# A change to a kernel

A Trainium2 kernel in raw Bass. Each change is traced through the code before it is run; then its result is given, and at the end why.

## The inputs

From the reference program:

~~~python
kernel_name = 'mk_gnn_resnorm_d4_gnn_r16_126f6d'
~~~

The reference program's inputs, by name, type and shape:

~~~text
x: float32 [6250, 128]
src: int32 [100000]
dst: int32 [100000]
L0_gnn_Wq: float32 [128, 128]
L0_gnn_Wk: float32 [128, 128]
L0_gnn_Wv: float32 [128, 128]
L0_gnn_Wo: float32 [128, 128]
L0_gnn_bo: float32 [128]
L0_gnn_W1: float32 [256, 128]
L0_gnn_b1: float32 [256]
L0_gnn_W2: float32 [128, 256]
L0_gnn_b2: float32 [128]
L0_gnn_bn1_w: float32 [128]
L0_gnn_bn1_b: float32 [128]
L0_gnn_bn2_w: float32 [128]
L0_gnn_bn2_b: float32 [128]
L1_gnn_Wq: float32 [128, 128]
L1_gnn_bq: float32 [128]
L1_gnn_Wk: float32 [128, 128]
L1_gnn_bk: float32 [128]
L1_gnn_Wv: float32 [128, 128]
L1_gnn_bv: float32 [128]
L1_gnn_Wskip: float32 [128, 128]
L1_gnn_bskip: float32 [128]
L1_gnn_Wbeta: float32 [384, 1]
L2_gnn_W1: float32 [128, 100]
L2_gnn_b1: float32 [100]
L2_gnn_W2: float32 [100, 100]
L2_gnn_b2: float32 [100]
L2_gnn_W3: float32 [100, 100]
L2_gnn_b3: float32 [100]
L2_gnn_W4: float32 [100, 128]
L2_gnn_b4: float32 [128]
L3_gnn_W1a: float32 [128, 256]
L3_gnn_b1a: float32 [256]
L3_gnn_W1b: float32 [256, 256]
L3_gnn_b1b: float32 [256]
L3_gnn_W2a: float32 [256, 256]
L3_gnn_b2a: float32 [256]
L3_gnn_W2b: float32 [256, 128]
L3_gnn_b2b: float32 [128]
~~~

## The kernel

This version passes the check below. Parts that the changes do not touch are left out, as marked.

~~~python
from contextlib import ExitStack
import concourse.bass as bass
from concourse import mybir
P = 128
NODES, EDGES, D = 6250, 100000, 128
BLOCKS = -(-NODES // P)
LAST = NODES - (BLOCKS - 1) * P
TILES = -(-EDGES // P)
GB = 7
GROUPS = BLOCKS // GB
GN = GB * P
HALF = 4
RINGS = 8
UNROLL = 2 * HALF
TURNS = -(-(TILES + BLOCKS - 1) // UNROLL)
STEPS = TURNS * UNROLL
ROWS = -(-TILES // P)
COLS = ROWS * P
assert BLOCKS == GROUPS * GB and STEPS + HALF <= COLS
NO_DST = 16384
BIG = 1e30
H0, C0 = 8, D // 8
H1, C1 = 4, D // 4
HID = 100
A0 = D + H0 + 1
A1 = D + H1
SC = COLS * H1
BANKS = 8
TRIOS = -(-BLOCKS // 3)
# ... lines 30 to 35 stand in the diff
BF16 = mybir.dt.bfloat16
F32R = mybir.dt.float32r
U8 = mybir.dt.uint8
U16 = mybir.dt.uint16
F16 = mybir.dt.float16
ALU = mybir.AluOpType
ACT = mybir.ActivationFunctionType
AX = mybir.AxisListType
ds = bass.ds
WIN = 8
WINDOWS = BLOCKS * P // WIN
SLOTS = P // WIN
WIDE = BLOCKS * WIN
WTURNS = -(-(TILES + WINDOWS - 1) // UNROLL)
WSTEPS = WTURNS * UNROLL
assert WTURNS % 2 == 0
WCOLS = 1664
assert WSTEPS + 2 < WCOLS and WCOLS % 4 == 0 and WCOLS // 4 <= 512 and SLOTS % 2 == 0
RING = 16
WGROUPS = WSTEPS // HALF
AT_GROUPS = TURNS
SC_TURN = 2 * RINGS
SC_PAIRS = 2 * TURNS // SC_TURN // 2
# ... lines 59 to 61 left out
assert (2 * SC_PAIRS + 1) * SC_TURN == 2 * TURNS and AT_GROUPS % 4 == 0 and WGROUPS % 4 == 0 and SC_TURN_GROUPS % 2 == 0 and SC_LEFT == 2
# ... lines 63 to 74 left out
class Memory:
    def __init__(self, nc, ctx):
# ... lines 77 to 79 left out
        self.column, at = {}, 0
        for name, n in COLUMNS:
            self.column[name] = col[:, at:at + n]
# ... lines 83 to 99 left out
        self.ps = ctx.enter_context(nc.psum_tensor("ps", [P, 8 * 512], F32))
        self.big = sb("big", BLOCKS * A0 + BLOCKS * D)[:, :]
    def shared(self, nc, ctx, tag=""):
# ... lines 103 to 134 left out
        self.hit, self.hitT = (split(both[:, k * UNROLL * P:(k + 1) * UNROLL * P], 2, HALF, P) for k in range(2))
        self.prod = take(HALF * D)
        self.msg = split(take(2 * HALF * A0), 2, HALF, A0)
# ... lines 138 to 152 left out
        after = rows[:, 0:n], rows[:, n:2 * n], pair[:, 0:n], self.stage_c[:, 0:n]
        self.ring4 = ([ring[:, k * n:(k + 1) * n] for k in range(4)] + list(after))[:RINGS]
        self.beta_of_sum, self.beta_of_skip = rows[:, 2 * n - 2 * D:2 * n - D], rows[:, 2 * n - D:2 * n]
        assert 2 * GN <= 2 * n - 2 * D and HALF * A1 <= n - 2 * D
# ... lines 157 to 159 left out
        half = 2 * HALF * P
        self.hit16 = split(hits[:, 0:half].bitcast(BF16), 4, P, HALF)
        self.local16 = hits[:, half:half + COLS // 2].bitcast(F16)
        self.ident16 = hits[:, half + COLS // 2:half + COLS // 2 + P // 2].bitcast(BF16)
# ... lines 164 to 176 left out
        self.w, at = {}, 0
# ... lines 178 to 182 left out
        self.spread, at = {}, 0
# ... lines 184 to 189 left out
    def bank(self, k, n=512):
        return self.ps[:, 512 * k:512 * k + n]
class Counting:
    def __init__(self, nc, ctx):
# ... lines 194 to 199 left out
        self.tables = sb("count_tables", WCOLS, I32)
# ... lines 201 to 211 left out
    def load_to(self, engine, regs, c):
        engine.load(regs[:HALF], self.tables[0:1, ds(c * HALF, HALF)])
    def load_of(self, engine, regs, c):
        engine.load(regs[HALF:], self.tables[32:33, ds(c * HALF, HALF)])
    def at(self, engine, regs):
        at = [engine.snap(r, min_val=0, max_val=RING * WIDE // 2) for r in regs]
# ... lines 218 to 225 left out
def count_place(dve, ct, c, r, first=0, last=WIDE):
# ... lines 227 to 232 left out
def count_stored(dve, ct, c, r):
    if isinstance(c, int):
# ... lines 235 to 254 left out
def count_store(sp, ct, regs, adj, c, r):
    sp.load(regs[:HALF], ct.tables[64:65, ds(c * HALF, HALF)])
    sp.load(regs[HALF:], ct.tables[96:97, ds(c * HALF, HALF)])
    for k in range(0, HALF, 2):
        slot = sp.snap(regs[k], min_val=0, max_val=RING * WIDE)
        to_block = sp.snap(regs[k + 1], min_val=0, max_val=(ADJ_BLOCKS - 1) * P)
        to_part = sp.snap(regs[HALF + k], min_val=0, max_val=(SLOTS - 2) * WIDE)
# ... lines 262 to 286 left out
def load_blocks(engine, regs, m, first):
    engine.load(regs, m.block[0:1, ds(first, HALF)])
    return [engine.snap(r, min_val=0, max_val=BLOCKS - 1) for r in regs]
def wait(engine, sem, n):
    if not (isinstance(n, int) and n <= 0):
        engine.wait_ge(sem, n)
def registers(nc, engine, name, n=HALF):
    return [engine.alloc_register(f"{name}{k}") for k in range(n)]
def plan(nc, m, t, again=False):
    with Phase(nc, "plan2" if again else "plan", "rows_in params_in made conv ranked compared counted stepped based "
# ... lines 297 to 333 left out
        def _(dve):
# ... lines 335 to 366 left out
            dve.tensor_scalar(block_of, block_of, -float(P), None, ALU.mult).then_inc(based, 1)
            dve.tensor_tensor(m.rows.rearrange("p a b -> p (a b)")[:, 0:COLS], ramp, tile_of, ALU.subtract).then_inc(based, 1)
            dve.wait_ge(based, 3)
            dve.tensor_scalar(m.block[:, :], m.rows.rearrange("p a b -> p (a b)")[:, 0:COLS], float(BLOCKS - 1),
# ... lines 371 to 393 left out
def gathers(pool, m, table, f, idx_copied, issued, free, gathered):
    with pool.Fori(0, TURNS) as i:
# ... lines 396 to 404 left out
def gathers4(pool, m, table, free, gathered, before):
    for j in range(2 * TURNS):
# ... lines 407 to 418 left out
        mm = pe.matmul(bank[:, k * P:(k + 1) * P], m.hit16[:, r, :, k], m.ident16, start=True, stop=True)
    return mm
def hits(dve, m, h, first):
    return dve.tensor_tensor(m.hit[:, h], copies(m.number[:, :], 1, HALF),
                             copies(m.local[:, ds(first, HALF)], 2, P), ALU.is_equal)
def sum_rows(nc, m, tag, table, f, sums, width):
    with Phase(nc, tag, "idx_copied issued free used added hit_ready", m.gathered) as (
            block, idx_copied, issued, free, used, added, hit_ready, *gathered):
        before = m.gathered_before
        m.gathered_before += 16 * TURNS
# ... lines 429 to 432 left out
        def _(pe):
            pe.sem_inc(free, 2)
            with pe.Fori(0, TURNS) as i:
                for h in range(2):
                    pe.wait_ge(hit_ready, 2 * i + h + 1)
                    for k in range(HALF):
# ... lines 439 to 441 left out
                        pe.matmul(m.bank(slot, f), m.hit[:, h, k, :], m.rows[:, slot, 0:f],
# ... lines 443 to 446 left out
        def _(dve):
            regs = registers(nc, dve, tag)
            dve.sem_inc(added, UNROLL)
            with dve.Fori(0, TURNS) as i:
# ... lines 451 to 460 left out
def attend(nc, m, ct, adj, table):
    with Phase(nc, "at0", "used added hit_ready turned copied q_ready multiplied "
               "reduced clipped weights_ready weighted ones_in narrowed converted", m.gathered4) as (
            block, used, added, hit_ready, turned, copied, q_ready, multiplied,
            reduced, clipped, weights_ready, weighted, ones_in, narrowed, converted, *gathered):
        before = m.gathered4_before
        m.gathered4_before += 64 * (2 * TURNS // RINGS)
# ... lines 468 to 470 left out
        def _(sp):
            regs = registers(nc, sp, "at0sp", 2 * HALF)
# ... lines 473 to 483 left out
        def _(pe):
            regs = registers(nc, pe, "at0pe")
            def products(j, r):
# ... lines 487 to 489 left out
                for k in range(HALF):
                    mm = pe.matmul(summed(k), m.hit[:, r % 2, k, :], m.msg[:, r % 2, k, :], start=True, stop=True)
# ... lines 492 to 503 left out
            def half(c, j, r):
                at = load_blocks(pe, regs, m, (j + 2) * HALF)
                for k in (0, 1) if r % 2 == 0 else (2, 3):
                    count_product(pe, m, ct, c, r // 2, k, 2 + k % 2, 2)
                turn(j + 2, (r + 2) % 4)
                products(j, r)
                queries(j + 2, r % 2, at)
# ... lines 511 to 515 left out
            for j in range(4):
                half(j // 2, j, j)
            with pe.Fori(1, TURNS // 2) as i:
                for r in range(4):
                    half(2 * i + r // 2, 4 * i + r, r)
        @block.scalar
        def _(act):
# ... lines 523 to 526 left out
            def convert(j, r):
                act.wait_ge(hit_ready, j + 1)
                wait(act, used, j * HALF)
                act.activation(m.hit[:, r % 2], m.hit16[:, r].rearrange("p n k -> p k n"), ACT.Copy).then_inc(converted, 1)
            def exps(j, h):
                act.wait_ge(clipped, j + 1)
                wait(act, used, j * HALF)
                act.activation(m.msg[:, h, :, D:D + H0], raw[:, h].rearrange("p (k n) -> p k n", k=HALF),
                               ACT.Exp, scale=float(C0) ** -0.5).then_inc(weights_ready, 1)
# ... lines 536 to 546 left out
            with act.Fori(1, TURNS // 2) as i:
# ... lines 548 to 553 left out
        def _(dve):
            regs = registers(nc, dve, "at0dve")
            dve.memset(m.msg[:, :, :, D + H0:A0], 1.0).then_inc(ones_in, 1)
            dve.memset(m.eps[:, :], 1e-5).then_inc(ones_in, 1)
            dve.sem_inc(added, HALF)
            count_regs = [registers(nc, dve, f"at0ct{k}", 2 * HALF) for k in range(2)]
# ... lines 560 to 562 left out
            def half(i, j, h, r, c, first=False):
# ... lines 564 to 599 left out
                lim = 5.0 * float(C0) ** 0.5
# ... lines 601 to 606 left out
                dve.wait_ge(weights_ready, j + 1)
                dve.tensor_tensor(m.msg[:, h, :, 0:D].rearrange("p k (n c) -> p k n c", c=C0),
                                  rows[:, :, D:2 * D].rearrange("p k (n c) -> p k n c", c=C0),
                                  copies(m.msg[:, h, :, D:D + H0], 3, C0), ALU.mult).then_inc(weighted, 1)
# ... lines 611 to 616 left out
            half(0, 0, 0, 0, 0, True)
            for j in range(1, RINGS):
                half(0, j, j % 2, j, j // 2)
            with dve.Fori(1, 2 * TURNS // RINGS) as i:
                for r in range(RINGS):
                    half(i, RINGS * i + r, r % 2, r, RINGS // 2 * i + r // 2)
# ... lines 623 to 626 left out
            at = load_blocks(dve, regs, m, (2 * TURNS - 1) * HALF)
            for k in range(HALF):
                to = m.sums[:, ds(at[k] * A0, A0)]
                dve.wait_ge(used, (2 * TURNS + 1) * HALF)
                dve.wait_ge(added, 2 * TURNS * HALF + k)
                dve.tensor_tensor(to, to, summed(k), ALU.add).then_inc(added, 1)
def score(nc, m, ct, adj, table, edge_values):
    with Phase(nc, "sc1", "free hit_ready turned copied q_ready multiplied reduced "
               + " ".join(f"kept{r}" for r in range(RINGS)), m.gathered4) as (
            block, free, hit_ready, turned, copied, q_ready, multiplied, reduced, *kept_gathered):
        before = m.gathered4_before
        m.gathered4_before += 64 * (2 * TURNS // RINGS)
# ... lines 639 to 643 left out
        def unrolled(engine, half):
            for r in range(SC_TURN):
                half(r, r, r // RINGS, [(AT_GROUPS + p, p) for p in places_of(r)])
            with engine.Fori(0, SC_PAIRS) as i:
                for r in range(2 * SC_TURN):
                    half(SC_TURN + 2 * SC_TURN * i + r, r, 2 + 4 * i + r // RINGS,
# ... lines 650 to 654 left out
        def _(sp):
            regs = registers(nc, sp, "sc1sp", 2 * HALF)
            def keep(j, r, filled, groups):
                q = r % RINGS
                first = isinstance(j, int) and j == 0
# ... lines 660 to 670 left out
            sp.wait_ge(kept[RINGS - 1], 16 * (2 * TURNS // RINGS))
# ... lines 672 to 676 left out
        def _(pe):
            regs = registers(nc, pe, "sc1pe")
# ... lines 679 to 689 left out
            def half(j, r, filled, groups):
                at = load_blocks(pe, regs, m, (j + 1) * HALF)
                for n, (c, p) in enumerate(groups):
                    for k in range(HALF):
                        count_product(pe, m, ct, c, p, k, k, HALF)
                    if n == 0:
                        turn(j + 2, (r + 2) % 4)
                queries(j + 1, (r + 1) % 2, at)
# ... lines 698 to 700 left out
            unrolled(pe, half)
# ... lines 702 to 705 left out
        def _(act):
# ... lines 707 to 710 left out
            def half(j, r, filled, groups):
                for n, (c, p) in enumerate(groups):
                    for k in range(HALF):
                        count_move(act, m, ct, c, p, k, k)
                    if n == 0:
                        copy(j + 2, r % 2)
            copy(0, 0)
            copy(1, 1)
            unrolled(act, half)
# ... lines 720 to 723 left out
        def _(dve):
            prod = m.prod[:, :].rearrange("p (k n) -> p k n", k=HALF)
            sets = [registers(nc, dve, f"sc1ct{k}", 2 * HALF) for k in range(2)]
            def half(j, r, filled, groups):
                first = isinstance(j, int) and j == 0
                q = r % RINGS
                for n, (c, p) in enumerate(groups):
                    real = n > 0 or not first
                    following = sets[p % 2]
                    if real:
                        to, of = ct.at(dve, sets[(p + 1) % 2])
                        count_stored(dve, ct, c - 1, p + 3)
                    def count(k):
                        if real:
                            count_add(dve, ct, c - 1, p + 3, k, to, of)
                    count_lo(dve, ct, c + 1, p + 1)
                    count(0)
                    count_place(dve, ct, c + 1, p + 1).then_inc(ct.hot, 1)
                    ct.load_to(dve, following, c)
                    count(1)
                    if n:
                        ct.load_of(dve, following, c)
                        count(2)
                        count(3)
                        continue
                    wait(dve, turned, j - 1)
                    hits16(dve, m, ct, (r + 2) % 4, (j + 2) * HALF).then_inc(hit_ready, 1)
                    ct.load_of(dve, following, c)
                    count(2)
                    dve.wait_ge(q_ready, j + 1)
                    dve.wait_ge(gathered[q], before + 64 * filled + 64)
                    wait(dve, reduced, j)
                    dve.tensor_tensor(prod, m.ring4[q].rearrange("p (k n) -> p k n", k=HALF)[:, :, 0:D],
                                      m.bank(6 + r % 2).rearrange("p (k n) -> p k n", k=HALF), ALU.mult).then_inc(multiplied, 1)
                    count(3)
                    dve.wait_ge(multiplied, j + 1)
                    dve.tensor_reduce(m.score[:, ds(j * HALF * H1, HALF * H1)],
                                      m.prod[:, :].rearrange("p (n c) -> p n c", c=C1), AX.X, ALU.add).then_inc(reduced, 1)
            hits16(dve, m, ct, 0, 0).then_inc(hit_ready, 1)
            hits16(dve, m, ct, 1, HALF).then_inc(hit_ready, 1)
            unrolled(dve, half)
            for c in range(tail[0] - 1, WGROUPS):
                if c + 1 == tail[1]:
                    count_hot(dve, ct, tail[1], tail[1])
                if c in tail:
                    ct.load_to(dve, sets[c % 2], c)
                    ct.load_of(dve, sets[c % 2], c)
                to, of = ct.at(dve, sets[c % 2])
                count_stored(dve, ct, c, c)
                for k in range(HALF):
                    count_add(dve, ct, c, c, k, to, of)
            dve.memset(m.score[:, STEPS * H1:SC], 0.0).then_inc(reduced, 1)
def places_of_blocks(dve, m, ct, vec):
    count = 0
    def then(op):
        nonlocal count
        count += 1
        op.then_inc(vec, 1)
        dve.wait_ge(vec, count)
    row = lambda t, size, first=0: t[0:1, first:first + size]
    block_f, bank_f, trio_f, trio_i = row(m.ring4[0], COLS), row(m.ring4[1], COLS), row(m.ring4[2], COLS), row(m.src, COLS)
# ... lines 785 to 792 stand in the diff
    then(dve.tensor_copy(trio_f, trio_i))
# ... lines 794 to 801 stand in the diff
    then(dve.memset(moved[:, 0:1], 0.0))
    then(dve.tensor_tensor_scan(moved[:, 1:EVACS + 1], one, whole, 0.0, ALU.add, ALU.min))
    then(dve.tensor_tensor(real, moved[:, 1:EVACS + 1], moved[:, 0:EVACS], ALU.subtract))
    then(dve.scalar_tensor_tensor(real, moved[:, 1:EVACS + 1], -float(TRIOS + 1), real, ALU.add, ALU.mult))
    then(dve.tensor_scalar(real, real, float(TRIOS), TRIO_SUMS / 4, ALU.add, ALU.mult))
    then(dve.tensor_scalar(bank_i, moved[:, 1:EVACS + 1], float(BANKS - 1), None, ALU.add))
    then(dve.tensor_scalar(bank_i, bank_i, BANKS - 1, None, ALU.bitwise_and))
# ... lines 809 to 817 stand in the diff
            block, used, made, hot, hit_ready, weights_ready, weighted, evacuated, closed, betaed, skipped, parted,
            read0, read1, read2, read3):
        by_skip = [m.hits[:, 0:GN], m.hits[:, GN:2 * GN], m.pick0, m.pick1, m.dst_rows, m.src.bitcast(F32), m.block.bitcast(F32)]
        read = (read0, read1, read2, read3)
        local16 = m.stage_c[:, 0:COLS // 2].bitcast(F16)
        hit16 = m.stage_c[:, COLS // 2:COLS // 2 + 2 * HALF * P].bitcast(BF16).rearrange("p (a n k) -> p a n k", a=4, k=HALF)
        nothing = m.prod[:, 0:TRIO_SUMS // 2].bitcast(BF16)
        hit = [m.hit[:, 0], m.hit[:, 1], m.hitT[:, 0], m.hitT[:, 1]]
        msg = [m.msg[:, 0, :, 0:A1], m.msg[:, 1, :, 0:A1]] + [
            m.ring4[r][:, 0:HALF * A1].rearrange("p (k n) -> p k n", n=A1) for r in (4, 5)]
        most = (BANKS - 1) * 512 + 2 * A1
        def column(value, last):
            return nc.s_assert_within(value, 0, last, skip_runtime_bounds_check_because="places_of_blocks makes no other columns")
        @block.sync
        def _(sp):
            def load(j, r):
                wait(sp, weighted, j - 3)
                sp.dma_start(m.ring4[r].rearrange("p (k n) -> p k n", k=HALF)[:, :, 0:D],
                             edge_values[ds(j * P, P), :].rearrange("p (k f) -> p k f", k=HALF)).then_inc(read[r], 16)
            for r in range(4):
                load(r, r)
            with sp.Fori(1, TURNS // 2) as i:
                for r in range(4):
                    load(4 * i + r, r)
        @block.gpsimd
        def _(pool):
            def half(j, r):
                wait(pool, used, j - 3)
                pool.tensor_copy(msg[r][:, :, D:A1],
                                 m.weight[:, ds(j * (HALF * H1), HALF * H1)].rearrange("p (k n) -> p k n", n=H1)).then_inc(weights_ready, 1)
            def skip_product(g):
                pool.tensor_tensor(blocks(by_skip[g]), blocks(m.feat[:, g * GN:(g + 1) * GN]), copies(m.beta_of_skip, 1, GB),
                                   ALU.mult).then_inc(skipped, 1)
            wbeta = m.spread["wbeta"]
            for j in range(4):
                half(j, j)
            pool.tensor_tensor(m.beta_of_sum, wbeta[:, 0:D], wbeta[:, 2 * D:3 * D], ALU.add).then_inc(betaed, 1)
            pool.tensor_tensor(m.beta_of_skip, wbeta[:, D:2 * D], wbeta[:, 2 * D:3 * D], ALU.subtract).then_inc(betaed, 1)
            pool.wait_ge(betaed, 2)
            for g in range(GROUPS):
                for r in range(4):
                    half(4 * (g + 1) + r, r)
                skip_product(g)
            with pool.Fori(GROUPS + 1, TURNS // 2) as i:
                for r in range(4):
# ... lines 863 to 911 stand in the diff
                of = column((both >> 11) * 512, (BANKS - 1) * 512)
                to = column((both & 2047) * 4, TRIOS * TRIO_SUMS)
                act.wait_ge(closed, j + 1)
                act.activation(m.sums[:, ds(to, TRIO_SUMS)], m.ps[:, ds(of, TRIO_SUMS)], ACT.Copy).then_inc(evacuated, 1)
            convert(0, 0)
            load(0)
            for j in range(TURN_HALVES):
                convert(j + 1, (j + 1) % 4)
                evacuate(j, j)
            with act.Fori(1, 2 * TURNS // TURN_HALVES) as i:
                load(TURN_HALVES * i)
                for r in range(TURN_HALVES):
                    convert(TURN_HALVES * i + r + 1, (r + 1) % 4)
                    evacuate(TURN_HALVES * i + r, r)
            load(2 * TURNS)
            for j in range(2 * TURNS, EVACS):
                evacuate(j, j % TURN_HALVES)
        @block.vector
        def _(dve):
            def weigh(j, r):
                wait(dve, used, j - 3)
                dve.tensor_tensor(
                    msg[r][:, :, 0:D].rearrange("p k (n c) -> p k n c", c=C1),
# ... lines 935 to 941 left out
            def half(i, j, r):
                one_hots(j + 1, (r + 1) % 4)
                dve.wait_ge(read[r], 16 * i + 16)
                weigh(j, r)
# ... lines 946 to 949 left out
            for j in range(4):
                half(0, j, j)
            with dve.Fori(1, TURNS // 2) as i:
                for r in range(4):
                    half(i, 4 * i + r, r)
# ... lines 955 to 994 left out
def softmax_weights(nc, m):
    with Phase(nc, "sw1", "linked first ends turned rowed seven chained back backed second maxed exped drawn stored") as (
# ... lines 997 to 1004 left out
        flat = m.hit.rearrange("p a k n -> p (a k n)")
        flat_t = m.hitT.rearrange("p a k n -> p (a k n)")
        flat_m = m.msg.rearrange("p a k n -> p (a k n)")
# ... lines 1008 to 1072 left out
        def _(act):
            for j in range(ROWS):
                act.wait_ge(maxed, ROWS + j + 1)
                act.activation(m.srow[:, j], m.srow[:, j], ACT.Exp, scale=float(C1) ** -0.5).then_inc(exped, 1)
# ... lines 1077 to 1102 left out
def turn_blocks(pe, m, bank, of, rows=P):
    for b in range(GB):
        out = m.ps[0:rows, 512 * bank + b * P:512 * bank + (b + 1) * P]
        mm = pe.transpose(out, of[:, b * P:b * P + rows], m.ident[:, :])
# ... lines 1107 to 1112 left out
def normalize(dve, m, at, to, stats, summing, root, rooted, inverted, step, g):
# ... lines 1114 to 1126 left out
    for b in range(GB):
        dve.tensor_scalar(to[:, b * P:(b + 1) * P], at[:, b * P:(b + 1) * P], two[:, b, 0:1], std[:, b:b + 1],
                          ALU.subtract, ALU.mult).then_inc(step, 1)
# ... lines 1130 to 1157 left out
def attend_out(nc, m, t):
    with Phase(nc, "ao0", "x_in0 x_in1 added inverted weighed turned copied out done degs rooted2 stats rooted scaled") as (
# ... lines 1160 to 1172 left out
        def _(dve):
# ... lines 1174 to 1188 left out
            for g in range(GROUPS):
# ... lines 1190 to 1193 left out
                dve.scalar_tensor_tensor(m.feat[:, g * GN:(g + 1) * GN], m.ps[:, 2048 * (g % 2) + 1024:2048 * (g % 2) + 1024 + GN],
                                         m.column["bo"], x[g % 2], ALU.add, ALU.add).then_inc(done, 1)
                piece_stats(dve, m, g, done, stats)
            batch_scale(dve, m, stats, m.column["n1w"], m.column["n1b"], rooted, scaled)
# ... lines 1198 to 1223 left out
def feed_forward(nc, m):
    with Phase(nc, "ff0", "normed hidden0 hidden1 relu0 relu1 out done stats rooted scaled") as (
# ... lines 1226 to 1230 left out
        def _(act):
# ... lines 1232 to 1237 left out
            for g in range(GROUPS):
                act.wait_ge(hidden0, g + 1)
                wait(act, out, g - 1)
                act.activation(act0[g % 2], m.ps[:, 0:GN], ACT.Relu, bias=m.column["b1"][:, 0:1]).then_inc(relu0, 1)
# ... lines 1242 to 1262 left out
        def _(dve):
            def relu(g):
                dve.wait_ge(hidden1, g + 1)
                wait(dve, out, g - 1)
                dve.tensor_scalar(act1[g % 2], m.ps[:, 1024:1024 + GN], m.column["b1"][:, 1:2], 0.0,
                                  ALU.add, ALU.max).then_inc(relu1, 1)
            relu(0)
            for g in range(GROUPS):
# ... lines 1271 to 1273 left out
                dve.scalar_tensor_tensor(m.feat[:, g * GN:(g + 1) * GN],
                                         m.ps[:, 2048 + 1024 * (g % 2):2048 + 1024 * (g % 2) + GN],
                                         m.column["b2"], x[g % 3], ALU.add, ALU.add).then_inc(done, 1)
                piece_stats(dve, m, g, done, stats)
            batch_scale(dve, m, stats, m.column["n2w"], m.column["n2b"], rooted, scaled)
def project1(nc, m, t, table, x_table):
    with Phase(nc, "pr1", "normed turned added stats aggregated rooted inverted lned turned2 copied2 projected evac x_in0 x_in1 "
# ... lines 1281 to 1284 left out
        before = m.stored_before
# ... lines 1286 to 1293 left out
        def _(sp):
            def load(g):
                wait(sp, added, g - 1)
                sp.dma_start(blocks(x[g % 2]), group_rows(t["x"], g)).then_inc(x_in[g % 2], 16)
            load(0)
            load(1)
            for g in range(GROUPS):
                if g + 2 < GROUPS:
                    load(g + 2)
# ... lines 1303 to 1401 left out
def skip_gate(nc, m, table, x_before, x_table):
    with Phase(nc, "sg1", "floored inverse scaled weighed summed logged gate apart xadded gated mixed stats aggregated rooted inverted "
# ... lines 1404 to 1416 left out
        scratch = m.hit.rearrange("p a k n -> p (a k n)")[:, 0:GN]
        skip = [m.feat[:, g * GN:(g + 1) * GN] for g in range(GROUPS)]
        @block.sync
        def _(sp):
            def load(g):
                wait(sp, mixed, g - 1)
                sp.dma_start(blocks(x[g % 2]), group_rows(x_before, g)).then_inc(x_in[g % 2], 16)
# ... lines 1424 to 1426 left out
            load(0)
            load(1)
            for g in range(GROUPS):
                if g + 2 < GROUPS:
                    load(g + 2)
# ... lines 1432 to 1440 left out
        def _(dve):
            def logits(g):
                r = g % 2
                s = blocks(m.sums[:, g * (GB * A1):(g + 1) * (GB * A1)], A1)
                wait(dve, scaled, g)
                dve.tensor_scalar(z, s[:, :, D:A1], 1e-16, None, ALU.max).then_inc(floored, 1)
# ... lines 1447 to 1544 left out
def plan_windows(nc, m, ct, t, table):
    with Phase(nc, "pw", "rows_in made vec compared counted picked drawn taken loaded0 loaded1 projected copied stored0 stored1") as (
# ... lines 1547 to 1558 left out
        def _(sp):
# ... lines 1560 to 1562 left out
            def load(g):
                wait(sp, projected, (g - 1) * GB)
                sp.dma_start(xT[g % 2], t["xT"][:, g * GN:(g + 1) * GN]).then_inc(loaded[g % 2], 16)
            load(0)
            load(1)
            sp.wait_ge(rows_in, 32)
            for g in range(GROUPS):
                if g + 2 < GROUPS:
                    load(g + 2)
# ... lines 1572 to 1588 left out
        def _(dve):
            n = 0
            def then(op):
                nonlocal n
                n += 1
                op.then_inc(vec, 1)
                dve.wait_ge(vec, n)
# ... lines 1596 to 1615 left out
            then(dve.scalar_tensor_tensor(by4(a), by4(m.window), -float(WIN), ps4(0), ALU.mult, ALU.add))
# ... lines 1617 to 1734 left out
        self.h, self.half = sb("dense_h", 2 * CHUNK), left(CHUNK)
# ... lines 1736 to 1745 left out
        self.one = sb("dense_one", P, U8)
# ... lines 1747 to 1750 left out
def dense(nc, m, d, t, tables, adj, out):
# ... lines 1752 to 1754 left out
    with Phase(nc, "de", names) as (
# ... lines 1756 to 1790 left out
        def _(sp):
            def load(g):
                u, kind, b, n, e = item(g)
                wait(sp, by_act, (g - 1) * SHARE["a"])
                wait(sp, by_dve, (g - 1) * SHARE["d"])
                wait(sp, by_pool, (g - 1) * SHARE["p"])
                sp.dma_start(d.counts[g % 2][:, 0:n * SLOTS * WIDE].rearrange("p (b w) -> p b w", b=n),
                             adj[b * P:(b + n) * P, :].rearrange("(b p) w -> p b w", p=P)).then_inc(counts_in[g % 2], 16)
# ... lines 1799 to 1842 left out
            sp.dma_start(tables["norm"], d.a[0:BLOCKS, 0:P]).then_inc(norm_out, 16)
            sp.wait_ge(norm_out, 16)
            sp.wait_ge(low, upto("low", 1))
# ... lines 1846 to 1855 left out
        def _(pool):
            for g in range(total):
                for k, who in enumerate(SHARES):
                    if who == "p":
                        to, of = moving_pair(g, k)
                        wait(pool, eaten, g * len(SHARES) + k - MOVING + 1)
                        pool.wait_ge(whole, g + 1)
                        pool.tensor_copy(to, of).then_inc(by_pool, 1)
        @block.tensor
        def _(pe):
            def step(g, k):
                u, kind, b, n, e = item(g)
                width = n * P
                hid = m.ps[:, 2 * 512:4 * 512].rearrange("p (o c) -> p o c", o=2)
                if kind == "gcn" and k == 4:
                    pe.wait_ge(relued, upto("relued", e))
                    for c in range(n):
                        mm = pe.matmul(m.bank(4)[:, c * P:(c + 1) * P], d.b[:, c * P:(c + 1) * P], d.g[u][:, :], start=True, stop=True)
                    mm.then_inc(projected, 1)
                if kind == "gcn_end" and k == 4:
                    pe.wait_ge(relued, upto("relued", e))
                    for c in range(n):
                        mm = pe.transpose(m.bank(4)[:, c * P:(c + 1) * P], d.b[:, c * P:(c + 1) * P], m.ident[:, :])
                    mm.then_inc(projected, 1)
                if kind in ("gin", "gin_right") and k == 2:
                    pe.wait_ge(copied, upto("copied", e))
                    for o in range(2):
                        c = slice(o * P, (o + 1) * P)
                        if kind == "gin":
                            mm = pe.matmul(hid[:, o, 0:width], d.w1a[:, c], d.a[:, 0:width], start=True, stop=True)
                        else:
                            pe.matmul(hid[:, o, 0:width], d.w2a[:, 0, c], rows_of(b, n), start=True, stop=False)
                            mm = pe.matmul(hid[:, o, 0:width], d.w2a[:, 1, c], d.a[:, 0:width], start=False, stop=True)
                    mm.then_inc(hidden, 1)
                if kind in ("gin", "gin_right") and k == 8:
                    wide = 2 * D if kind == "gin" else D
                    pe.wait_ge(relu0, upto("relu0", e))
                    pe.wait_ge(relu1, upto("relu1", e))
                    for c in range(n):
                        for o in range(2):
                            mm = pe.matmul(m.ps[:, 2048 + c * wide:2048 + (c + 1) * wide], d.b[:, o * CHUNK + c * P:o * CHUNK + (c + 1) * P],
                                           (d.w1b if kind == "gin" else d.w2b)[:, o, :], start=(o == 0), stop=(o == 1))
                    mm.then_inc(projected, 1)
            pe.transpose(m.ps[0:BLOCKS, 6 * 512:6 * 512 + P], m.norm[:, :], m.ident[:, :]).then_inc(turned_norm, 1)
            for g in range(total):
# ... lines 1901 to 1910 left out
                for k, who in enumerate(SHARES):
                    s, some = group(k)
                    if fresh:
                        pe.wait_ge(high, upto("high", u * CUTS + holding(s + some - 1)))
                        pe.wait_ge(low, upto("low", u * CUTS + holding(s + some - 1)))
# ... lines 1916 to 1931 left out
        def _(act):
            def higher(u, b, n, e):
                act.wait_ge(cut, upto("cut", e))
                act.activation(target(u, b, n, 0), d.cut[:, 0:n * P].bitcast(F32).rearrange("p (b f) -> p b f", f=P),
                               ACT.Copy).then_inc(high, 1)
            def step(g, k):
                u, kind, b, n, e = item(g)
                width = n * P
                y = m.bank(g % 2, width)
                if normed(kind) and k == 2:
                    act.wait_ge(scaled, upto("scaled", e))
                    act.activation(d.b[:, 0:width], d.a[:, 0:width], ACT.Relu, bias=m.column[f"c{u + 1}"]).then_inc(relued, 1)
                if kind in ("gin", "gin_right") and k == 2:
                    act.wait_ge(eaten, (g + 1) * len(SHARES))
                    act.activation(d.a[:, 0:width], y, ACT.Copy).then_inc(copied, 1)
                if kind in ("gin", "gin_right") and k == 5:
                    act.wait_ge(hidden, upto("hidden", e))
                    act.activation(d.b[:, 0:width], m.bank(2, width), ACT.Relu,
                                   bias=m.column["b1a" if kind == "gin" else "b2a"][:, 0:1]).then_inc(relu0, 1)
                if kind == "gin" and k == 12:
                    act.wait_ge(rowed, upto("rowed", e))
                    two = d.h[:, 0:2 * width].rearrange("p (b o f) -> p b o f", o=2, f=P)
                    act.activation(rows_of(b, n).rearrange("p (b f) -> p b f", f=P), two[:, :, 1, :], ACT.Relu)
                    act.activation(d.half[:, 0:width].rearrange("p (b f) -> p b f", f=P), two[:, :, 0, :],
                                   ACT.Relu).then_inc(relued, 1)
                if kind in ("gcn_end", "gin_right") and k == (10 if kind == "gcn_end" else 13):
                    act.wait_ge(aggregated, upto("aggregated", e))
                    act.activation(d.root[:, 0:n], d.two[:, 0:n, 1], ACT.Sqrt, bias=m.eps[:, 0:1]).then_inc(rooted, 1)
                if kind != "gin_right" and k == {"gcn": 10, "gcn_end": 14, "gin": 15, "gin_left": 2}[kind]:
                    higher(u, b, n, e)
                if kind == "gin_left" and k == 4:
                    act.wait_ge(eaten, (g + 1) * len(SHARES))
                    act.wait_ge(low, upto("low", e))
                    act.activation(rows_of(b, n), y, ACT.Copy).then_inc(copied, 1)
            for e in range(4):
                higher(-1, ITEMS[e][2], ITEMS[e][3], e)
            for g in range(total):
                for k, who in enumerate(SHARES):
# ... lines 1970 to 1974 left out
                    if who == "a":
                        to, of = moving_pair(g, k)
                        wait(act, eaten, g * len(SHARES) + k - MOVING + 1)
                        act.wait_ge(whole, g + 1)
# ... lines 1979 to 1982 left out
        def _(dve):
            def fill(g):
# ... lines 1985 to 1990 left out
                op.then_inc(whole, 1)
            def cutting(rows, n, e):
                wait(dve, high, upto("high", e - 1))
                wait(dve, low, upto("low", e - 1))
                dve.tensor_scalar(d.cut[:, 0:n * P], rows.bitcast(I32), KEPT_BITS, KEPT_BITS,
                                  ALU.logical_shift_right, ALU.logical_shift_left).then_inc(cut, 1)
            def lower(rows, u, b, n, e):
                dve.wait_ge(cut, upto("cut", e))
                dve.tensor_tensor(target(u, b, n, 1), rows.rearrange("p (b f) -> p b f", f=P),
                                  d.cut[:, 0:n * P].bitcast(F32).rearrange("p (b f) -> p b f", f=P), ALU.subtract).then_inc(low, 1)
# ... lines 2001 to 2017 left out
            def step(g, k):
# ... lines 2019 to 2026 left out
                if kind == "gcn" and k == 7:
                    dve.wait_ge(projected, upto("projected", e))
                    wait(dve, low, upto("low", e - 1))
# ... lines 2030 to 2038 left out
                if kind == "gcn_end" and k == 7:
                    dve.wait_ge(projected, upto("projected", e))
                    dve.wait_ge(x_in[g % 2], 16 * seen(("gcn_end", "gin_right"), g))
                    dve.tensor_tensor(d.half[:, 0:width], turned, d.x_in[g % 2][:, 0:width], ALU.add).then_inc(rowed, 1)
# ... lines 2043 to 2050 left out
                if kind in ("gin", "gin_right") and k == 5:
                    dve.wait_ge(hidden, upto("hidden", e))
                    dve.tensor_scalar(d.b[:, CHUNK:CHUNK + width], m.bank(3, width),
                                      m.column["b1a" if kind == "gin" else "b2a"][:, 1:2], 0.0, ALU.add, ALU.max).then_inc(relu1, 1)
# ... lines 2055 to 2069 left out
                if kind == "gin_right" and k == 11:
# ... lines 2071 to 2076 left out
                    dve.scalar_tensor_tensor(d.half[:, 0:width], h, 0.0, d.x_in[g % 2][:, 0:width], ALU.max, ALU.add).then_inc(rested, 1)
# ... lines 2078 to 2083 left out
            dve.tensor_copy(d.one[:, :], m.ident[:, :]).then_inc(padded, 1)
# ... lines 2085 to 2098 left out
            for g in range(total):
                for k, who in enumerate(SHARES):
# ... lines 2101 to 2105 left out
                    if who == "d":
                        to, of = moving_pair(g, k)
                        wait(dve, eaten, g * len(SHARES) + k - MOVING + 1)
                        dve.wait_ge(whole, g + 1)
# ... lines 2110 to 2201 left out
def gin_step(nc, m, table):
    with Phase(nc, "gs3", "staged turned copied hidden relu0 relu1 projected biased placed stored done") as (
# ... lines 2204 to 2206 left out
        def _(act):
            act.sem_inc(done, 1)
            with act.Fori(0, GROUPS) as g:
# ... lines 2210 to 2214 left out
                act.activation(act0, m.ps[:, 1024:1024 + GN], ACT.Relu, bias=m.column["b1a"][:, 0:1]).then_inc(relu0, 1)
# ... lines 2216 to 2232 left out
        def _(dve):
            with dve.Fori(0, GROUPS) as g:
                s = m.sums[:, ds(g * 2 * GN, 2 * GN)]
                dve.wait_ge(hidden, g * 2 + 2)
                dve.tensor_scalar(act1, m.ps[:, 2048:2048 + GN], m.column["b1a"][:, 1:2], 0.0, ALU.add, ALU.max).then_inc(relu1, 1)
# ... lines 2238 to 2252 left out
def gin_end(nc, m, out):
    with Phase(nc, "gf3", "staged turned copied0 copied1 hidden relu0 relu1 projected vec stats summing rooted inverted lned stored done") as (
# ... lines 2255 to 2259 left out
        def _(act):
            act.sem_inc(done, 1)
            with act.Fori(0, GROUPS) as g:
# ... lines 2263 to 2267 left out
                act.activation(m.stage_a[:, :], m.ps[:, 2048:2048 + GN], ACT.Relu, bias=m.column["b2a"][:, 0:1]).then_inc(relu0, 1)
# ... lines 2269 to 2291 left out
        def _(dve):
            a, b = m.stage_a[:, :], m.stage_b[:, :]
            with dve.Fori(0, GROUPS) as g:
# ... lines 2295 to 2297 left out
                dve.tensor_scalar(b, m.ps[:, 3072:3072 + GN], m.column["b2a"][:, 1:2], 0.0, ALU.add, ALU.max).then_inc(relu1, 1)
# ... lines 2299 to 2305 left out
        def _(sp):
# ... lines 2307 to 2313 left out
            whole = (GB - 1) * P
            sp.dma_start(out[first:first + whole, :].rearrange("(b p) f -> p b f", p=P),
                         blocks(m.stage_c[:, 0:whole])).then_inc(stored, 16)
            sp.dma_start(out[first + whole:NODES, :], m.stage_c[0:LAST, whole:whole + P]).then_inc(stored, 16)
# ... lines 2318 to 2331 left out
def program(nc, t, out):
    tables = {n: nc.dram_tensor(f"table_{n}", (BLOCKS * P, f), F32, kind="Internal").ap() for n, f in
              (("kv", 2 * D), ("kv1", 2 * D), ("h1", HID), ("h2", HID), ("h3", HID), ("h4", D), ("x", D), ("g", 2 * D), ("x0", D), ("x1", D))}
    edge_values = nc.dram_tensor("edge_values", (2 * TURNS * P, HALF * D), F32, kind="Internal").ap()
    tables["norm"] = nc.dram_tensor("table_norm", (BLOCKS, P), F32, kind="Internal").ap()
# ... lines 2337 to 2341 left out
        ct = Counting(nc, first)
# ... lines 2343 to 2415 left out
~~~

## The check

Each version is built for the chip and then run in the instruction-level simulator with its race detector on. The run must end, and the outputs must be finite and agree with the reference within bounds. A version can fail by a data race, a semaphore race, a deadlock, NaN or inf, wrong values, a read of memory that it has not written, or a refusal by the build. The simulator fills memory that was never written with NaN and refuses most reads of bytes that still belong to an earlier tile. The race detector takes semaphore waits and drains, with what follows from them, as order. Queue order serves between TensorE's matmuls and transposes, except in the row-tile case below; on another engine it does not order a compute instruction's write after an earlier compute instruction's read, whatever the distance. It also counts as data races, when nothing orders them, two engines on one PSUM bank and 32-partition quadrant, reads included; two matmuls from different row tiles of one tiling mode into one bank and quadrant; and two Pool instructions in which different Q7 cores both read or both write the same 16 partitions, the cores being counted from each operand's start partition. A wait on an engine's compute instruction covers its earlier compute instructions. Most reads of SBUF or PSUM bytes last written under another tensor's name are refused, padding included.

## Change 1, to the kernel above

~~~diff
--- before.py
+++ after.py
@@ -30,6 +30,7 @@
 TRIO_SUMS = 3 * A1
 EVACS = 2 * TURNS + 8
 TURN_HALVES = 8
+PE_WORDS = HALF + 1
 assert 2 * TURNS % TURN_HALVES == 0 and EVACS % TURN_HALVES == 0
 F32 = mybir.dt.float32
 I32 = mybir.dt.int32
@@ -785,8 +786,8 @@
     whole, one, real = row(m.ring4[3], EVACS), row(m.ring4[3], EVACS, 256), row(m.ring4[3], EVACS, 512)
     moved = row(m.prod, EVACS + 1)
     bank_i = row(m.ring4[3], EVACS, 768).bitcast(I32)
-    for_pe = ct.tables[0:1, 0:2 * EVACS].rearrange("p (j n) -> p j n", n=2)
-    for_act = ct.tables[0:1, 2 * EVACS:3 * EVACS]
+    for_pe = ct.tables[0:1, 0:PE_WORDS * EVACS].rearrange("p (j n) -> p j n", n=PE_WORDS)
+    for_act = ct.tables[0:1, PE_WORDS * EVACS:(PE_WORDS + 1) * EVACS]
     then(dve.tensor_copy(block_f, m.block[0:1, :]))
     then(dve.tensor_scalar(trio_i, m.block[0:1, :], 43.0, None, ALU.mult))
     then(dve.tensor_scalar(trio_i, trio_i, 7, None, ALU.arith_shift_right))
@@ -794,8 +795,8 @@
     then(dve.tensor_scalar(trio_i, trio_i, BANKS - 1, None, ALU.bitwise_and))
     then(dve.tensor_copy(bank_f, trio_i))
     then(dve.scalar_tensor_tensor(block_f, trio_f, -3.0, block_f, ALU.mult, ALU.add))
-    then(dve.tensor_scalar(bank_f, bank_f, 512.0 / 4, None, ALU.mult))
-    then(dve.scalar_tensor_tensor(block_f, block_f, A1 / 4, bank_f, ALU.mult, ALU.add))
+    then(dve.tensor_scalar(bank_f, bank_f, 512.0, None, ALU.mult))
+    then(dve.scalar_tensor_tensor(block_f, block_f, float(A1), bank_f, ALU.mult, ALU.add))
     then(dve.tensor_copy(whole, trio_f[:, 0:EVACS * HALF:HALF]))
     then(dve.memset(whole[:, 2 * TURNS:EVACS], float(TRIOS)))
     then(dve.memset(one, 1.0))
@@ -809,9 +810,9 @@
     then(dve.tensor_copy(whole, bank_i))
     then(dve.scalar_tensor_tensor(for_act, whole, float(1 << 11), real, ALU.mult, ALU.add))
     step = lambda k: block_f[:, k:EVACS * HALF:HALF]
-    then(dve.scalar_tensor_tensor(for_pe[:, :, 0], step(1), float(1 << 10), step(0), ALU.mult, ALU.add))
-    then(dve.scalar_tensor_tensor(one, step(3), float(1 << 10), step(2), ALU.mult, ALU.add))
-    then(dve.scalar_tensor_tensor(for_pe[:, :, 1], whole, float(1 << 20), one, ALU.mult, ALU.add))
+    for k in range(HALF):
+        then(dve.tensor_copy(for_pe[:, :, k], step(k)))
+    then(dve.tensor_scalar(for_pe[:, :, HALF], whole, 512.0, None, ALU.mult))
 def sum_values(nc, m, ct, edge_values):
     with Phase(nc, "va1", "used made hot hit_ready weights_ready weighted evacuated closed betaed skipped parted "
                "read0 read1 read2 read3") as (
@@ -863,49 +864,54 @@
                     half(4 * i + r, r)
         @block.tensor
         def _(pe):
-            regs = registers(nc, pe, "va1pe", 2 * TURN_HALVES)
-            def load(j):
-                pe.load(regs, ct.tables[0:1, ds(j * 2, 2 * TURN_HALVES)])
+            sets = [registers(nc, pe, f"va1pe{k}_", 2 * PE_WORDS) for k in range(2)]
+            def load(j, q):
+                pe.load(sets[q], ct.tables[0:1, ds(j * PE_WORDS, 2 * PE_WORDS)])
             def nought(at, opens, n=TRIO_SUMS):
                 return pe.matmul(m.ps[:, at], nothing[:, 0:P], nothing[:, 0:n], start=opens, stop=not opens)
-            def half(j, r):
+            def words(r):
+                return sets[r // 2 % 2][r % 2 * PE_WORDS:(r % 2 + 1) * PE_WORDS]
+            def closing(r):
+                return pe.snap(words(r)[HALF], min_val=0, max_val=(BANKS - 1) * 512)
+            def half(j, r, ahead=True):
                 last = isinstance(j, int) and j >= 2 * TURNS
-                low, high = (pe.snap(x, min_val=0, max_val=(1 << 23) - 1) for x in regs[2 * r:2 * r + 2])
-                done = ds(column((high >> 20) * 512, (BANKS - 1) * 512), TRIO_SUMS)
-                nought(ds(column((high >> 20) * 512, (BANKS - 1) * 512), 4), False, 4).then_inc(closed, 1)
+                nought(ds(closing(r), 4), False, 4).then_inc(closed, 1)
                 if not last:
-                    at = [column(x * 4, most) for x in (low & 1023, low >> 10, high & 1023, (high >> 10) & 1023)]
                     pe.wait_ge(hit_ready, j + 1)
-                    pe.wait_ge(weights_ready, j + 1)
                     pe.wait_ge(weighted, j + 1)
                     for k in range(HALF):
-                        mm = pe.matmul(m.ps[:, ds(at[k], A1)], hit[r % 4][:, k, :], msg[r % 4][:, k, :], start=False, stop=False)
+                        at = pe.snap(words(r)[k], min_val=0, max_val=most)
+                        mm = pe.matmul(m.ps[:, ds(at, A1)], hit[r % 4][:, k, :], msg[r % 4][:, k, :], start=False, stop=False)
                     mm.then_inc(used, 1)
-                pe.wait_ge(evacuated, j + 1)
-                nought(done, True)
+                if not (isinstance(j, int) and j == 0):
+                    pe.wait_ge(evacuated, j)
+                    nought(ds(closing(r - 1), TRIO_SUMS), True)
+                if r % 2 == 0 and ahead:
+                    load(j + 2, (r // 2 + 1) % 2)
             pe.wait_ge(made, 2)
             for k in range(BANKS):
                 nought(slice(512 * k, 512 * k + TRIO_SUMS), True)
-            load(0)
+            load(0, 0)
             for j in range(TURN_HALVES):
                 half(j, j)
             with pe.Fori(1, 2 * TURNS // TURN_HALVES) as i:
-                load(TURN_HALVES * i)
                 for r in range(TURN_HALVES):
                     half(TURN_HALVES * i + r, r)
-            load(2 * TURNS)
             for j in range(2 * TURNS, EVACS):
-                half(j, j % TURN_HALVES)
+                half(j, j % TURN_HALVES, j + 2 < EVACS)
+            pe.wait_ge(evacuated, EVACS)
+            nought(ds(closing(EVACS - 1), TRIO_SUMS), True)
             for k in range(BANKS):
                 nought(slice(512 * k, 512 * k + 4), False, 4)
         @block.scalar
         def _(act):
             regs = registers(nc, act, "va1act", TURN_HALVES)
             def load(j):
-                act.load(regs, ct.tables[0:1, ds(j + 2 * EVACS, TURN_HALVES)])
+                act.load(regs, ct.tables[0:1, ds(j + PE_WORDS * EVACS, TURN_HALVES)])
             def convert(j, r):
                 act.wait_ge(hot, j + 1)
                 wait(act, used, j - 3)
+                act.wait_ge(weights_ready, j + 1)
                 act.activation(hit[r], hit16[:, r].rearrange("p n k -> p k n"), ACT.Copy).then_inc(hit_ready, 1)
             def evacuate(j, r):
                 both = act.snap(regs[r], min_val=0, max_val=(1 << 14) - 1)
~~~

### Trace

1. The hunks in order.
 - Constants: `PE_WORDS = HALF + 1` = 5.
 - Table layout: `for_pe` becomes 5 words per half, and `for_act` moves to word `PE_WORDS * EVACS` of `ct.tables`.
 - Scale: `bank_f` and `block_f` hold full PSUM columns instead of columns / 4.
 - Table fill: four strided copies into `for_pe[:, :, k]` and one scaled bank word replace the packing.
 - PE block of va1: two register sets of 10; `load(j, q)`; the `weights_ready` wait leaves PE; the zeroing of the closed bank moves from half j to half j+1; `evacuated` is waited one later; a final zeroing follows the loop.
 - ACT block: the table offset changes, and `convert` gains `act.wait_ge(weights_ready, j + 1)`.

2. Sizes. TILES = 782, BLOCKS = 49, TURNS = ceil(830/8) = 104, so 2*TURNS = 208 and EVACS = 216. A1 = 132, TRIO_SUMS = 396, TRIOS = 17, COLS = 896. `for_pe` takes 1080 words and `for_act` words 1080 to 1295, inside WCOLS = 1664. `step(k)` is `block_f[:, k:864:4]`, 216 elements inside 896. The shapes agree.

3. Do the words hold the right numbers? `block_f` = 132*(block mod 3) + 512*bank, at most 264 + 3584 = 3848, which equals `most` = 7*512 + 264. All are exact in fp32 and land as int32 through the copy. `whole` was refilled from `bank_i` by `tensor_copy(whole, bank_i)`, so word 4 is 512*bank, at most 3584. Every write goes through `then`, which waits on `vec`. `one` keeps its scan contents and nothing printed reads it later. This closes.

4. Could a register set be reloaded while still needed? `words(r)` picks set r//2 % 2. At j = 2, r = 2 uses set 1, zeroes with `closing(1)` from set 0, and only then runs `load(4, 0)`. At r = 0 in the loop, `words(-1)` gives -1//2 % 2 = 1 and -1 % 2 = 1, the second half of set 1, which holds half 8i-1. At j = 214, `ahead` is false, so the set for 212 and 213 is not replaced. `closing(215)` reads set 1, slot 1. The last load is at j = 212, words 1070 to 1079, inside the table. The register rotation is sound.

5. Could half j+1 add into a bank that half j closed before the zeroing wipes it? The closed bank is (moved-1) mod 8, so the next trio to use it is moved+7. With about 2041 edges per block, a trio spans about 50 tiles, or about 12 halves, so with an even spread that trio is far off. The drawn inputs are not printed, but for such a spread the delay is harmless to values.

6. Which bank is closed in the first halves? `moved[0]` = 0 and the scan takes min(previous + 1, trio). With trio 0 at tiles 0 and 4, moved stays 0 for j = 0 and j = 1. The bank is (0 + 7) & 7 = 7 in both. When no trio is finished, ACT still copies that bank, only to the spare place TRIOS. So consecutive halves normally name the same bank, and `for_act` carries the same `whole`.

7. Is ACT's read of bank 7 ordered with PE's next write there?
 - Half 0: `nought(ds(closing(r), 4), False, 4).then_inc(closed, 1)` writes bank 7 and closed becomes 1. PE then waits only `hit_ready` 1 and `weighted` 1 and runs its matmuls. `if not (isinstance(j, int) and j == 0)` skips the evacuation wait.
 - Half 1 begins with `nought` on columns 3584 to 3587, bank 7 again, with no wait before it.
 - ACT: `convert(0)`, `convert(1)`, then `evacuate(0)`, which waits `closed` 1 and reads 396 columns from 3584.
 - `hit_ready` 1 comes from `convert(0)`, earlier than `evacuate(0)`, so PE has no signal that the read is done. ACT's wait for 1 says nothing of the second increment either.
 The write of half 1 and the read of `evacuate(0)` share a bank, all four quadrants and even bytes, with nothing between them. In the removed code `pe.wait_ge(evacuated, j + 1)` ended half j before the next `nought`.

8. Does the relation recover in a middle trip? Take j = 100: half 100 waits `evacuated` 100, which covers evacuations 0 to 99, and zeroes the bank of 99. Half 101 opens with a `nought` into its closing bank while `evacuate(100)` may still read. Those banks are equal unless moved changes between the two. The zeroing of the bank of 99 in half 100 also falls, unless moved changes between the two, in the bank that `evacuate(100)` reads, and `closed` 101 was raised before it. So two pairs per half are unordered. The Trainium skill's PSUM page says that TensorE writing while ScalarE reads one bank and quadrant raises a collision, and that the hardware does not arbitrate it. That the four columns only add zero does not help.

9. The moved `weights_ready` wait. For a PE half j it is covered: `hit_ready` j+1 follows `convert(j)`, which waited `weights_ready` j+1. What of the last convert? ACT's loop reaches i = 25, r = 7 and calls `convert(208, 0)`, which waits `weights_ready` 209. Pool calls `half` for j = 0 to 3, then 4 to 31 in the group loop, then i = 8 to 51, up to j = 207. That is 208 increments, and the printed Pool block ends there. Could another engine add one? Some DVE lines are left out, but the printed Pool `half` is the only increment visible. So ACT would stop at `convert(208)`, `evacuate(207)` would not run, and PE half 208 would stay at `evacuated` 208.

10. The remaining edits. The final `pe.wait_ge(evacuated, EVACS)` expects 216, which the ACT loops would supply if they ended. `most` and `closing` bounds match step 3. Nothing new is out of range.

11. Weighing. At least two faults stand. The unordered PE write against the ACT read of bank 7 is met at halves 0 and 1, right at the start of va1, on every schedule as far as semaphore order goes. The missing 209th `weights_ready` comes only at the last convert, some 200 halves later. The forecast is that the race detector reports the PSUM bank first, with the hang as the second possibility.

Verdict before the run: it fails with a data race (chance of passing: 3 in 100).

### Result

The version failed with a data race.

~~~text
PsumBankConflict: PSUM bank conflict (core 0): PE WRITE(ps) and the earlier Activation READ(ps) both use PSUM bank 7, partitions 0-31, and nothing orders them: the earlier instruction is Activation instruction #2572 and engine PE is only synchronized with Activation instructions through #2570.
Prior Instruction I-28601 : ACT Activation out=[dt.float32@big_set:R[Activation_tmp_28599][[12985, 128], [1, 396]]] in=[dt.float32@ps_set:R[Activation_tmp_28591][[4096, 128], [1, 396]], 0, 1, 0] func=ActivationFunctionType.Copy  update:S[va1_evacuated]++1
Current Instruction I-27709 :  PE Matmult out=[dt.float32@ps_set:R[PE_tmp_27707][[4096, 128], [1, 4]]] in=[dt.bfloat16@arena_set+20736:[[54420, 128], [1, 4]], dt.bfloat16@arena_set+20736:[[54420, 128], [1, 128]]] start_tensor_calc=False stop_tensor_calc=True tile_size=(128, 128) tile_position=(0, 0)  update:S[va1_closed]++1
~~~

## Trying a fix

Step 7 found it: the message's PE write of 4 columns is half 1's `nought`, its Activation read of 396 columns is `evacuate(0)`, both on bank 7. Closing must follow the `evacuated` wait. Step 9's missing 209th `weights_ready` needs mending too; DVE's 208 halves can carry it.

~~~diff
--- before.py
+++ after.py
@@ -876,5 +876,4 @@
             def half(j, r, ahead=True):
                 last = isinstance(j, int) and j >= 2 * TURNS
-                nought(ds(closing(r), 4), False, 4).then_inc(closed, 1)
                 if not last:
                     pe.wait_ge(hit_ready, j + 1)
@@ -887,4 +886,5 @@
                     pe.wait_ge(evacuated, j)
                     nought(ds(closing(r - 1), TRIO_SUMS), True)
+                nought(ds(closing(r), 4), False, 4).then_inc(closed, 1)
                 if r % 2 == 0 and ahead:
                     load(j + 2, (r // 2 + 1) % 2)
@@ -912,5 +912,4 @@
                 act.wait_ge(hot, j + 1)
                 wait(act, used, j - 3)
-                act.wait_ge(weights_ready, j + 1)
                 act.activation(hit[r], hit16[:, r].rearrange("p n k -> p k n"), ACT.Copy).then_inc(hit_ready, 1)
             def evacuate(j, r):
@@ -949,4 +948,5 @@
                 one_hots(j + 1, (r + 1) % 4)
                 dve.wait_ge(read[r], 16 * i + 16)
+                dve.wait_ge(weights_ready, j + 1)
                 weigh(j, r)
             dve.memset(nothing, 0.0).then_inc(made, 1)
~~~

Each closing write and zeroing now follows all earlier evacuations, while `evacuate(j)` may overlap only the matmuls of half j+1, which use other banks for an evenly spread graph. The final wait still expects 216. DVE waits at most 208 for `weights_ready`, so the tail should end. The risk is that `weigh` likely, but not visibly, raises `weighted` once per half, and that trios are assumed to keep clear of the closed bank. Chance of passing: 85 in 100.

The patched version passed the check.

The run confirms that the four hunks together pass; nothing ran on a chip. The patch cures both faults: `evacuate(j)` keeps its overlap with the matmuls of half j+1, and PE stays free of the `weights_ready` wait. It gives up ACT as the carrier of that wait and holds `weigh(j, r)` behind Pool's copy. That `weigh` alone raises `weighted` rests on left-out lines. No other printed place needs mending.

## Why change 1 failed

The Trainium skill's PSUM page gives the rule: a TensorE write and a ScalarE read on one bank and quadrant at the same time raise `PSUM_COLLISION`, and colliding reads mostly return wrong data. Before the change, `pe.wait_ge(evacuated, j + 1)` at the end of half j protected the next opening `nought`. For the count, a wait needs as many increments as its last trip names. A chip would be harmed if write and read overlapped in time (not run).

The trace in hindsight. The forecast before the run was right. Step 7 decided it, with step 6 supplying bank 7 for both halves. That the reported pair is half 1 against `evacuate(0)` is likely, since a later pair could show the same distance.

Step 8's second pair, the zeroing against `evacuate(100)`, is not in the message; the patched version orders it too.

Step 9's count recounts correctly from the printed lines: Pool gives 208 increments, while `convert(208, 0)` waits for 209. In the patched version DVE waits instead, for 208 at most. The hang itself never showed in a run. Step 9 rested partly on left-out DVE lines, and step 5 on an assumed even spread of edges.

To carry over. When a wait on a PSUM reader is deferred by one iteration, check every PE write between its old and new place, even one that adds zero, for the bank still being read. When a wait is moved to an engine that runs one iteration ahead, recount the producer's increments for the last trip.
